# A change to a kernel

A Trainium2 kernel in raw Bass. Each change is traced through the code before it is run; then its result is given, and at the end why.

## The inputs

The reference program's inputs, by name, type and shape:

~~~text
L0_attn_x: float32 [4, 512, 128]
L0_attn_wq: float32 [1024, 128]
L0_attn_bq: float32 [1024]
L0_attn_wk: float32 [1024, 128]
L0_attn_bk: float32 [1024]
L0_attn_wv: float32 [1024, 128]
L0_attn_bv: float32 [1024]
L0_attn_wo: float32 [128, 1024]
L0_attn_bo: float32 [128]
L0_ffn_keys: float32 [16, 128]
L0_ffn_w1: float32 [16, 512, 128]
L0_ffn_b1: float32 [16, 512]
L0_ffn_w2: float32 [16, 128, 512]
L0_ffn_b2: float32 [16, 128]
L0_ffn_rw: float32 [16, 128]
L0_ffn_rb: float32 [16]
L0_c: float32 [4, 128]
L0_wmod: float32 [128, 768]
~~~

## The kernel

This version passes the check below. Parts that the changes do not touch are left out, as marked.

~~~python
import concourse.bass as bass
from concourse import mybir
from contextlib import ExitStack
B, S, E = 4, 512, 128
H, DH = 16, 64
HP = H * DH // 128
TOK = B * S
NT = TOK // 128
QT = S // 128
NX, F, TOPK = 16, 512, 4
FT = F // 128
UNITS = HP * B
WS = 16.0
SCORE_SCALE = DH ** -0.5
EPS = 1e-5
NEG = -1.0e30
FAR = 3.0e38
def adaln_block(nc, x, c_t, wmod, w_qkv, b_qk, bv_t, wo_t, bo_rows, keys_t, rw_t, rb_row, w1_t, b1_t, w2_t, b2,
                cos_sin, causal, identity, out):
    f32, f16 = mybir.dt.float32, mybir.dt.float16
    ALU = mybir.AluOpType
    ACT = mybir.ActivationFunctionType
    AX = mybir.AxisListType
    ds = bass.ds
    with ExitStack() as ctx:
        def sb(name, shape, dt=f32):
            return ctx.enter_context(nc.sbuf_tensor(name, shape, dt))
        def sem(name):
            return ctx.enter_context(nc.semaphore(name))
        x_tok = sb("x_tok", [128, NT, E])
        big = sb("big", [128, UNITS * S])
        vo = big[:, :].rearrange("p (g b i d) -> p g b i d", g=HP, b=B, i=QT)
        w_raw = big[:, 0:3 * 1024]
        xn = big[:, UNITS * S - NT * E:UNITS * S].rearrange("p (t e) -> p t e", t=NT)
        h_f32 = sb("h_f32", [128, TOK])
        h_hi = sb("h_hi", [128, TOK], f16)
        h_lo = sb("h_lo", [128, TOK], f16)
        w_hi = sb("w_hi", [128, 3, 1024], f16)
        w_lo = sb("w_lo", [128, 3, 1024], f16)
# ... lines 40 to 48 left out
        wo_hi, wo_lo = (wo_halves[:, n * HP * E:(n + 1) * HP * E] for n in range(2))
        bo_b = sb("bo_b", [128, E])
        c_col = sb("c_col", [128, B])
        c_tmp = sb("c_tmp", [128, B])
# ... lines 53 to 55 left out
        mod_t = sb("mod_t", [128, 4, B])
        gate_a = sb("gate_a", [128, B, E])
        gate_b = sb("gate_b", [128, B, E])
        sign_t = sb("sign_t", [128, B, E])
# ... lines 60 to 79 left out
        ot_lo = [pt_sb[n // 2][n % 2][:, :].bitcast(f16)[:, S:2 * S] for n in range(4)]
        o_mid = [sb(f"o_mid{v}", [128, S]) for v in range(2)]
        h_sq = rot_c + rot_s
        k_t = sb("k_t", [128, NX])
# ... lines 84 to 102 left out
        def carve(cols, dt=f32):
            words = cols if dt == f32 else cols // 2
            ap = big[:, at[0]:at[0] + words]
            at[0] += words
            return ap if dt == f32 else ap.bitcast(dt)
# ... lines 108 to 116 left out
        bank = [ctx.enter_context(nc.psum_tensor(f"bank{n}", [128, 512], f32)) for n in range(8)]
        ld_c, ld_wm, ld_k, ld_b = sem("ld_c"), sem("ld_wm"), sem("ld_k"), sem("ld_b")
        consts, silu_e, silu_v, mod_mm, mod_ev = sem("consts"), sem("silu_e"), sem("silu_v"), sem("mod_mm"), sem("mod_ev")
        split_hi, split_lo = sem("split_hi"), sem("split_lo")
        dve_own = sem("dve_own")
        ln_var, ln_rstd, ln_xn, ln_tr, ln_f32, ln_hi, ln_lo = (sem(n) for n in (
            "ln_var", "ln_rstd", "ln_xn", "ln_tr", "ln_f32", "ln_hi", "ln_lo"))
        ld_x = [sem(f"ld_x{b}") for b in range(B)]
        v_mm, v_ev_a, v_ev_v = sem("v_mm"), sem("v_ev_a"), sem("v_ev_v")
        ld_wv, ld_wqk, ld_wo, ld_bv = sem("ld_wv"), sem("ld_wqk"), sem("ld_wo"), sem("ld_bv")
        bv_here, bvwo_mm, bo_done, wo_hi_done, wo_lo_done = (sem(n) for n in (
            "bv_here", "bvwo_mm", "bo_done", "wo_hi_done", "wo_lo_done"))
        gate_here = sem("gate_here")
        proj_mm, raw_done, bias_here, swapped, sin_done, cos_done, rot_sum, qk_hi_done, qk_lo_done = (sem(n) for n in (
            "proj_mm", "raw_done", "bias_here", "swapped", "sin_done", "cos_done", "rot_sum", "qk_hi_done", "qk_lo_done"))
        score_mm, masked, exp_done, pt_mm, pt_a, pt_b, pv_mm, o_ev = (sem(n) for n in (
            "score_mm", "masked", "exp_done", "pt_mm", "pt_a", "pt_b", "pv_mm", "o_ev"))
        ot_mm, wo_mm, wo_ev = sem("ot_mm"), sem("wo_mm"), sem("wo_ev")
        ot_hi_done, ot_lo_done = sem("ot_hi_done"), sem("ot_lo_done")
        sq_done, kw_done, logit_mm, logit_ev, shifted, gexp, gates_done, gt_mm, gt_ev, b2_mm, acc_set = (
            sem(n) for n in ("sq_done", "kw_done", "logit_mm", "logit_ev", "shifted", "gexp", "gates_done",
                             "gt_mm", "gt_ev", "b2_mm", "acc_set"))
        wx_ld = [sem("wx_ld0"), sem("wx_ld1")]
        wx_split, wx_own = sem("wx_split"), sem("wx_own")
        up_mm, gelu_done, g_hi_a, g_split, down_mm, weigh, acc_add = (sem(n) for n in (
            "up_mm", "gelu_done", "g_hi_a", "g_split", "down_mm", "weigh", "acc_add"))
        wx_hi_done, b1_here = sem("wx_hi_done"), sem("b1_here")
        o_ev_inv, kw_own, g_hi_v = sem("o_ev_inv"), sem("kw_own"), sem("g_hi_v")
        b2_ws, logit_c_mm, logit_c_done = sem("b2_ws"), sem("logit_c_mm"), sem("logit_c_done")
        fin, stored = sem("fin"), sem("stored")
        def before(hp, b, i, back):
            g = (b * QT + i) - back
            return (hp, g // QT, g % QT) if g >= 0 else (hp - 1, B + g // QT, g % QT)
        LAG = 3
        def ahead(hp, b):
            return (hp, b + 2) if b + 2 < B else (hp + 1, b + 2 - B)
        block = ctx.enter_context(nc.Block())
        @block.sync
        def _(sp):
            sp.dma_start(c_col[:, :], c_t).then_inc(ld_c, 16)
            for b in range(B):
                sp.dma_start(x_tok[:, b * QT:(b + 1) * QT, :],
                             x[b * S:(b + 1) * S, :].rearrange("(t p) e -> p t e", p=128)).then_inc(ld_x[b], 16)
                if b == 0:
                    sp.dma_start(ident[:, :], identity).then_inc(ld_wm, 16)
                    sp.dma_start(wm[:, :, :], wmod.rearrange("p (m e) -> p m e", m=6)).then_inc(ld_wm, 16)
            sp.dma_start(w_raw[:, 2048:3072], w_qkv[:, 2048:3072]).then_inc(ld_wv, 16)
            sp.dma_start(bv_col[:, :], bv_t).then_inc(ld_bv, 16)
            sp.dma_start(bo_b[:, :], bo_rows).then_inc(ld_bv, 16)
            sp.dma_start(wo_sb[:, :, :], wo_t.rearrange("p (g e) -> p g e", g=HP)).then_inc(ld_wo, 16)
            sp.dma_start(w_raw[:, 0:2048], w_qkv[:, 0:2048]).then_inc(ld_wqk, 16)
            sp.dma_start(rope[:, :, :], cos_sin).then_inc(ld_b, 16)
# ... lines 169 to 193 left out
        def _(pe):
            mm = nc.tensor.matmul
            def three(dst, a_hi, a_lo, b_hi, b_lo, first=True, last=True):
                mm(dst, a_hi, b_hi, start=first, stop=False)
                mm(dst, a_hi, b_lo, start=False, stop=False)
                return mm(dst, a_lo, b_hi, start=False, stop=last)
# ... lines 200 to 208 left out
            def ln_transposes(ln, b):
                pe.wait_ge(ln_xn, ln * B + b + 1)
                if ln == 1 and b:
                    pe.wait_ge(ln_f32, B + b)
                for i in range(QT):
                    last = nc.tensor.transpose(bank[6 if ln else 4 + b][:, i * 128:(i + 1) * 128],
                                               xn[:, b * QT + i, :], ident[:, :])
                last.then_inc(ln_tr, 1)
# ... lines 217 to 223 left out
            def project(hp, b, m):
                u = hp * B + b
                if m > 0 or not (isinstance(u, int) and u == 0):
                    pe.wait_ge(raw_done, u * 2 + m)
                toks = slice(b * S, (b + 1) * S)
                cols = ds(hp * 128, 128)
                three(bank[0][:, :], w_hi[:, m, cols], w_lo[:, m, cols], h_hi[:, toks], h_lo[:, toks]).then_inc(proj_mm, 1)
            pe.wait_ge(split_lo, 1)
            for b in range(B):
                pe.wait_ge(ln_lo, b + 1)
                for k in range(8):
                    i, part = k // 2, k % 2
# ... lines 236 to 245 left out
                    else:
                        pe.wait_ge(ln_f32, k - 3)
                    rows = slice(b * S + i * 128, b * S + (i + 1) * 128)
                    cols = slice(part * 512, part * 512 + 512)
                    three(bank[k][:, :], h_hi[:, rows], h_lo[:, rows], w_hi[:, 2, cols], w_lo[:, 2, cols]).then_inc(v_mm, 1)
                    if k == 3:
                        pe.wait_ge(split_lo, 3)
                        pe.wait_ge(v_ev_a, b * QT + 1)
                        project(0, b // 2, b % 2)
            def scores(hp, b, i):
# ... lines 256 to 263 left out
                for k, (q_part, k_part) in enumerate(parts):
                    for a in range(2):
                        rows = slice(a * 64, a * 64 + 64)
                        last = mm(bank[4 + (i % 2) * 2 + a][:, 0:n], q_part[0][v][rows, i * 128:(i + 1) * 128],
                                  k_part[1][v][rows, 0:n], start=k == 0, stop=k == 2)
                        if k == 2:
                            last.then_inc(score_mm, 1)
            def transposes(hp, b, i):
                u = hp * B + b
                g = u * QT + i
                for a in range(2):
                    pe.wait_ge(exp_done, g * 2 + (a + 1))
                    if i > 0 or not (isinstance(u, int) and u == 0):
                        pe.wait_ge((pt_a, pt_b)[a], g)
                    for j in range(i + 1):
                        last = nc.tensor.transpose(bank[2 + a][:, j * 128:(j + 1) * 128],
                                                   p_sb[i][a][:, j * 128:(j + 1) * 128], ident[:, :])
                    last.then_inc(pt_mm, 1)
# ... lines 282 to 295 left out
            def group(hp, first=False, final=False):
                for b in range(B):
                    for i in range(QT):
                        scores(hp, b, i)
                        if i % 2 == 0 and not (final and b >= B - 2):
                            project(*ahead(hp, b), i // 2)
                        if i == 1 and not (first and b == 0):
                            values(*before(hp, b, i, LAG + 2))
                        if not (first and b == 0 and i < LAG):
                            transposes(*before(hp, b, i, LAG))
                        if i > 0 and not (first and b == 0):
                            values(*before(hp, b, i, LAG + 1))
            pe.wait_ge(v_ev_a, NT)
            pe.wait_ge(v_ev_v, NT)
            group(0, first=True)
            with pe.Fori(1, HP - 1) as hp:
                group(hp)
            group(HP - 1, final=True)
            for i in range(QT - LAG, QT):
                transposes(HP - 1, B - 1, i)
                values(HP - 1, B - 1, i - 1)
            values(HP - 1, B - 1, QT - 1)
            pe.wait_ge(o_ev, UNITS)
            def out_transposes(n):
                b, hp = divmod(n, HP)
                if n >= 4:
                    pe.wait_ge(ot_lo_done, n - 3)
                for i in range(QT):
                    last = nc.tensor.transpose(bank[n % 4][:, i * 128:(i + 1) * 128], vo[:, hp, b, i, :], ident[:, :])
                last.then_inc(ot_mm, 1)
            def out_product(n):
                b, hp = divmod(n, HP)
                pe.wait_ge(wo_lo_done, 1)
                pe.wait_ge(ot_lo_done, n + 1)
                if hp == 0 and b >= 2:
                    pe.wait_ge(wo_ev, b - 1)
                for i in range(QT):
                    toks = slice(i * 128, (i + 1) * 128)
                    cols = slice(hp * E, (hp + 1) * E)
                    parts = ((ot_hi, wo_hi), (ot_hi, wo_lo), (ot_lo, wo_hi))
                    for k, (o_part, w_part) in enumerate(parts):
                        last = mm(bank[4 + b % 2][:, toks], o_part[n % 4][:, toks], w_part[:, cols],
                                  start=hp == 0 and i == 0 and k == 0, stop=hp == HP - 1 and k == 2, skip_group_check=True)
                last.then_inc(wo_mm, 1)
            def logits(b):
                pe.wait_ge(logit_c_done, 1)
                pe.wait_ge(ln_f32, B + b + 1)
                pe.wait_ge(sq_done, b + 1)
                for t in range(b * QT, (b + 1) * QT):
                    dst = bank[7][:, t * NX:(t + 1) * NX]
                    own = slice((t % QT) * 128, (t % QT + 1) * 128)
                    mm(dst, h_f32[:, t * 128:(t + 1) * 128], k_w[:, :], start=True, stop=False)
                    last = mm(dst, h_sq[b][:, own], minus[:, :], start=False, stop=True)
                last.then_inc(logit_mm, 1)
            def gate_transposes(b):
                pe.wait_ge(gates_done, b + 1)
                if b:
                    pe.wait_ge(gt_ev, b)
                for i in range(QT):
                    last = nc.tensor.transpose(bank[6][0:NX, i * 128:(i + 1) * 128], gates[:, b * QT + i, :], ident[:, :])
                last.then_inc(gt_mm, 1)
            def output_bias(b):
                pe.wait_ge(gt_ev, b + 1)
                if b:
                    pe.wait_ge(acc_set, b)
                else:
                    pe.wait_ge(b2_ws, 1)
                    pe.wait_ge(shifted, B)
                for i in range(QT):
                    t = b * QT + i
                    last = mm(bank[7][:, i * 128:(i + 1) * 128], gates_t[:, t * 128:(t + 1) * 128], b2_sb[:, :],
                              start=True, stop=True)
                last.then_inc(b2_mm, 1)
            for k in range(B):
                for j in range(HP):
                    if k == 0 and j == 3:
                        pe.wait_ge(kw_done, 1)
                        mm(bank[7][:, 0:NX], ones[:, :], k_neg[:, :], start=True, stop=False)
                        mm(bank[7][:, 0:NX], ones[0:1, :], rb_sb[0:1, :], start=False, stop=True).then_inc(logit_c_mm, 1)
                    out_transposes(k * HP + j)
                    if k or j >= 3:
                        out_product(k * HP + j - 3)
                    if j == 1 and k >= 2:
                        logits(k - 2)
                    if j == 6 and k:
                        ln_transposes(1, k - 1)
            for n in range(B * HP - 3, B * HP):
                out_product(n)
            logits(B - 2)
            def up(e, w, tb):
                n = e * B + tb
                toks = slice(tb * S, (tb + 1) * S)
                if tb == 0:
                    pe.wait_ge(wx_split, e + 1)
                for f in range(FT):
                    if not (isinstance(n, int) and n == 0):
                        pe.wait_ge(gelu_done, n * FT + (f + 1 - FT))
                    cols = slice(f * 128, (f + 1) * 128)
                    three(bank[f][:, :], wx_hi[w][:, cols], wx_lo[w][:, cols], h_hi[:, toks], h_lo[:, toks]).then_inc(up_mm, 1)
            def down(e, w, tb):
                n = e * B + tb
                v = tb % 2
                pe.wait_ge(g_split, n * FT + FT)
                pe.wait_ge(g_hi_a, n * 2 + 2)
                if not (isinstance(n, int) and n < 2):
                    pe.wait_ge(weigh, n - 1)
                for i in range(QT):
                    toks = slice(i * 128, (i + 1) * 128)
                    for f in range(FT):
                        cols = slice(F + f * 128, F + (f + 1) * 128)
                        last = three(bank[4 + v][:, toks], g_hi[v][f][:, toks], g_lo[v][f][:, toks],
                                     wx_hi[w][:, cols], wx_lo[w][:, cols], first=f == 0, last=f == FT - 1)
                last.then_inc(down_mm, 1)
            def expert_pair(pair, first=False):
                for w in range(2):
                    for tb in range(B):
# ... lines 412 to 414 left out
                        if first and w == 0:
                            pe.wait_ge(ln_lo, B + tb + 1)
                        up(pair * 2 + w, w, tb)
                        if first and n == 0:
# ... lines 419 to 433 left out
        def _(act):
            act.wait_ge(ld_c, 16)
            nc.scalar.activation(c_tmp[:, :], c_col[:, :], ACT.Exp, scale=-1.0).then_inc(silu_e, 1)
            act.wait_ge(ld_wv, 16)
            nc.scalar.activation(w_hi[:, 2, :], w_raw[:, 2048:3072], ACT.Copy, scale=WS).then_inc(split_hi, 1)
            for n, gate in enumerate((gate_a, gate_b)):
                act.wait_ge(mod_mm, n + 2)
                nc.scalar.activation(gate[:, :, :], bank[1 + n][:, :].rearrange("p (b e) -> p b e", b=B),
                                     ACT.Copy).then_inc(gate_here, 1)
            def ln_round(ln, b):
                act.wait_ge(ln_f32, ln * B + b + 1)
                toks = slice(b * S, (b + 1) * S)
                nc.scalar.activation(h_hi[:, toks], h_f32[:, toks], ACT.Copy).then_inc(ln_hi, 1)
            ln_round(0, 0)
            act.wait_ge(ld_wqk, 16)
            for m in range(2):
                nc.scalar.activation(w_hi[:, m, :], w_raw[:, m * 1024:(m + 1) * 1024], ACT.Copy, scale=WS).then_inc(split_hi, 1)
            for b in range(1, B):
                ln_round(0, b)
            def qk_round(hp, b, m):
                act.wait_ge(rot_sum, (hp * B + b) * 2 + (m + 1))
                nc.scalar.activation(qk_hi[m][b], rot[m][:, :], ACT.Copy).then_inc(qk_hi_done, 1)
            def fetch_bias(hp):
                nc.scalar.activation(bqk_now[:, :], bqk[:, :, ds(hp, 1)].squeeze(2), ACT.Copy).then_inc(bias_here, 1)
            def unscale(hp, b, m):
                u = hp * B + b
                act.wait_ge(bias_here, hp + 1)
                if not (isinstance(u, int) and u == 0):
                    act.wait_ge(rot_sum, u * 2 + (m - 1))
                act.wait_ge(proj_mm, u * 2 + (m + 1))
                nc.scalar.activation(raw[m][:, :], bank[0][:, :], ACT.Identity, bias=bqk_now[:, m:m + 1],
                                     scale=1.0 / WS).then_inc(raw_done, 1)
            def exps(hp, b, i):
                n = (i + 1) * 128
                for a in range(2):
                    k = 2 * i + a
                    act.wait_ge(masked, (hp * B + b) * 8 + (k + 1))
                    nc.scalar.activation(p_sb[i][a][:, 0:n], p_sb[i][a][:, 0:n], ACT.Exp,
                                         bias=row_max[b % 2][:, k:k + 1], scale=-1.0,
                                         accum_out=row_sum[b % 2][:, k:k + 1]).then_inc(exp_done, 1)
            def evacuate(hp, b, i):
                act.wait_ge(pt_mm, ((hp * B + b) * QT + i) * 2 + 1)
                n = (i + 1) * 128
                nc.scalar.activation(pt_sb[i % 2][0][:, 0:n], bank[2][:, 0:n], ACT.Copy).then_inc(pt_a, 1)
# ... lines 478 to 496 left out
            act.wait_ge(bvwo_mm, 1)
            nc.scalar.activation(wo_hi, wo_sb[:, :, :].rearrange("p g e -> p (g e)"), ACT.Copy, scale=WS).then_inc(wo_hi_done, 1)
            big_v = big[:, :].rearrange("p (g r) -> p g r", g=HP)
            for b in range(B):
                for i in range(QT):
                    act.wait_ge(split_lo, 3)
                    act.wait_ge(v_mm, b * 8 + 2 * i + 1)
                    nc.scalar.activation(big_v[:, 0:4, b * S + i * 128:b * S + (i + 1) * 128],
                                         bank[2 * i][:, :].rearrange("p (g d) -> p g d", g=4), ACT.Copy,
                                         scale=1.0 / WS).then_inc(v_ev_a, 1)
                    if i == 1:
                        unscale(0, b // 2, b % 2)
# ... lines 509 to 513 left out
            group(HP - 1, final=True)
            for i in range(QT - LAG, QT):
                evacuate(HP - 1, B - 1, i)
            def round_weights(e, w):
                act.wait_ge(wx_ld[w], (e - w) * 16 + 32)
                if not (isinstance(e, int) and e < 2):
                    act.wait_ge(down_mm, e * B - B)
                nc.scalar.activation(wx_hi[w], wx_raw[w], ACT.Copy, scale=WS).then_inc(wx_hi_done, 1)
            def square(b):
                act.wait_ge(ln_f32, B + b + 1)
                nc.scalar.activation(h_sq[b][:, :], h_f32[:, b * S:(b + 1) * S], ACT.Square).then_inc(sq_done, 1)
            def gate_exp(b):
                act.wait_ge(shifted, b + 1)
                tiles = gates[:, b * QT:(b + 1) * QT, :]
                nc.scalar.activation(tiles, tiles, ACT.Exp).then_inc(gexp, 1)
            round_weights(0, 0)
            for k in range(B):
                for j in range(HP):
                    n = k * HP + j
                    act.wait_ge(ot_mm, n + 1)
                    if n >= 4:
                        act.wait_ge(wo_mm, n - 3)
                    nc.scalar.activation(ot_hi[n % 4], bank[n % 4][:, :], ACT.Copy).then_inc(ot_hi_done, 1)
                    if j == 5 and k >= 2:
                        gate_exp(k - 2)
                        if k == B - 1:
                            nc.scalar.activation(c_tmp[:, :], c_col[:, :], ACT.Gelu)
                    if j == 7 and k:
                        square(k - 1)
                        ln_round(1, k - 1)
            def hidden(e, w, tb):
                n = e * B + tb
                v = tb % 2
                if tb == 0:
                    act.wait_ge(ld_k, 80)
                    nc.scalar.activation(b1_now[w][:, :], b1_sb[:, ds(e, 1), :].squeeze(1), ACT.Copy).then_inc(b1_here, 1)
                    act.wait_ge(b1_here, e + 1)
                for f in range(FT):
                    act.wait_ge(up_mm, n * FT + (f + 1))
                    if not (isinstance(n, int) and n < 2):
                        act.wait_ge(g_split, n * FT + (f + 1 - 2 * FT))
                    nc.scalar.activation(g_f32[v][f], bank[f][:, :], ACT.Gelu,
                                         bias=b1_now[w][:, f:f + 1], scale=1.0 / WS).then_inc(gelu_done, 1)
                for f in range(2):
                    act.wait_ge(gelu_done, n * FT + (f + 1))
                    if not (isinstance(n, int) and n < 2):
                        act.wait_ge(down_mm, n - 1)
# ... lines 561 to 581 left out
        def _(dve):
            own = [0]
            def step(ins):
                own[0] += 1
                ins.then_inc(dve_own, 1)
                dve.wait_ge(dve_own, own[0])
# ... lines 588 to 590 left out
            v.memset(half[:, :], -0.5).then_inc(consts, 1)
            v.memset(ws_col[:, :], WS).then_inc(consts, 1)
            v.memset(logit[:, :, NX:NX + 4], -FAR).then_inc(consts, 1)
            dve.wait_ge(ld_c, 16)
            dve.wait_ge(silu_e, 1)
            step(v.tensor_scalar_add(c_tmp[:, :], c_tmp[:, :], 1.0))
            step(v.reciprocal(c_tmp[:, :], c_tmp[:, :]))
            step(v.tensor_tensor(silu_c[:, :], c_col[:, :], c_tmp[:, :], ALU.mult))
            v.tensor_copy(silu_b[:, :, :], silu_c[:, :].unsqueeze(2).broadcast_to([128, B, 128])).then_inc(silu_v, 1)
            def ln_statistics(ln, b):
                tiles = range(b * QT, (b + 1) * QT)
                for t in tiles:
                    v.bn_stats(stats[:, t, :], x_tok[:, t, :]).then_inc(dve_own, 1)
                own[0] += QT
                dve.wait_ge(dve_own, own[0])
                for t in tiles:
                    v.bn_aggr(mv[:, t, :], stats[:, t, :]).then_inc(dve_own, 1)
                own[0] += QT
                dve.wait_ge(dve_own, own[0])
                v.tensor_scalar_add(var_e[:, b * QT:(b + 1) * QT], mv[:, b * QT:(b + 1) * QT, 1], EPS).then_inc(ln_var, 1)
            def ln_normalise(ln, b):
                dve.wait_ge(ln_rstd, ln * B + b + 1)
                for t in range(b * QT, (b + 1) * QT):
                    last = v.tensor_scalar(xn[:, t, :], x_tok[:, t, :], mv[:, t, 0:1], rstd[:, t:t + 1],
                                           ALU.subtract, ALU.mult)
                last.then_inc(ln_xn, 1)
            def ln_modulate(ln, b):
                dve.wait_ge(ln_tr, ln * B + b + 1)
                v.tensor_scalar(h_f32[:, b * S:(b + 1) * S], bank[6 if ln else 4 + b][:, :], mod_t[:, 2 * ln + 1, b:b + 1],
                                mod_t[:, 2 * ln, b:b + 1], ALU.mult, ALU.add).then_inc(ln_f32, 1)
            def ln_low(ln, b):
                dve.wait_ge(ln_hi, ln * B + b + 1)
                toks = slice(b * S, (b + 1) * S)
                v.tensor_tensor(h_lo[:, toks], h_f32[:, toks], h_hi[:, toks], ALU.subtract).then_inc(ln_lo, 1)
            def weights_low(m):
                n = (m + 1) % 3
                dve.wait_ge(split_hi, n + 1)
                v.scalar_tensor_tensor(w_lo[:, m, :], w_raw[:, m * 1024:(m + 1) * 1024], WS, w_hi[:, m, :],
                                       ALU.mult, ALU.subtract).then_inc(split_lo, 1)
            for b in range(B):
                dve.wait_ge(ld_x[b], 16)
# ... lines 632 to 635 left out
            dve.wait_ge(ld_bv, 32)
            v.tensor_copy(bv_wide[:, :, :], bv_col[:, :].unsqueeze(2).broadcast_to([128, HP, 128])).then_inc(bv_here, 1)
            dve.wait_ge(mod_mm, 1)
            v.tensor_copy(mod_t[:, :, :], bank[0][:, 0:4 * B].rearrange("p (m b) -> p m b", m=4)).then_inc(mod_ev, 1)
# ... lines 640 to 644 left out
            weights_low(2)
            ln_low(0, 0)
            dve.wait_ge(bvwo_mm, 1)
            v.tensor_tensor(bo_b[:, :], bank[3][:, 0:E], bo_b[:, :], ALU.add).then_inc(bo_done, 1)
            for b in range(1, B):
                ln_modulate(0, b)
            weights_low(0)
            weights_low(1)
            for b in range(1, B):
                ln_low(0, b)
            dve.wait_ge(split_lo, 3)
            dve.wait_ge(ln_tr, B)
            neighbours = [p ^ 1 for p in range(32)]
            def rotate(hp, b, m):
                n = (hp * B + b) * 2 + m
                if not (isinstance(n, int) and n < 2):
                    dve.wait_ge(rot_sum, n - 1)
                dve.wait_ge(raw_done, n + 1)
                v.memset(waited[:, QT + m:QT + m + 1], 0.0)
                v.stream_shuffle(rot_s[m][:, :], raw[m][:, :], neighbours).then_inc(swapped, 1)
                dve.wait_ge(swapped, n + 1)
                v.tensor_tensor(rot_s[m][:, :], rot_s[m][:, :], rope[:, 1, :], ALU.mult).then_inc(sin_done, 1)
            def mask_and_max(hp, b, i):
                n = (i + 1) * 128
                dve.wait_ge(score_mm, (hp * B + b) * 8 + (2 * i + 2))
                v.memset(waited[:, i:i + 1], 0.0)
                for a in range(2):
                    k = 2 * i + a
                    v.tensor_tensor_reduce(out=p_sb[i][a][:, 0:n], in0=bank[4 + (i % 2) * 2 + a][:, 0:n],
                                           in1=mask[:, S - n:S], scale=-SCORE_SCALE, scalar=FAR, op0=ALU.add,
                                           op1=ALU.min, accum_out=row_max[b % 2][:, k:k + 1]).then_inc(masked, 1)
            def evacuate(hp, b, i):
                dve.wait_ge(pt_mm, ((hp * B + b) * QT + i) * 2 + 2)
                n = (i + 1) * 128
                v.tensor_copy(pt_sb[i % 2][1][:, 0:n], bank[3][:, 0:n]).then_inc(pt_b, 1)
            def invert(hp, b):
                u = hp * B + b
                dve.wait_ge(exp_done, u * 8 + 8)
                v.reciprocal(row_inv[:, :, :], row_sum[b % 2][:, :].rearrange("p (i a) -> p i a", a=2)).then_inc(o_ev_inv, 1)
            def output(hp, b):
                u = hp * B + b
                dve.wait_ge(o_ev_inv, u + 1)
                dve.wait_ge(pv_mm, u * 4 + 4)
                v.tensor_tensor(big[:, ds(hp * (B * S) + b * S, S)].rearrange("p (i a d) -> p i a d", i=QT, a=2),
                                bank[1][:, :].rearrange("p (i a d) -> p i a d", i=QT, a=2),
                                row_inv[:, :, :].unsqueeze(3).broadcast_to([128, QT, 2, DH]), ALU.mult).then_inc(o_ev, 1)
            def keep_size(gate):
                step(v.tensor_scalar(sign_t[:, :, :], gate[:, :, :], 0.0, 2.0, ALU.is_ge, ALU.mult))
                step(v.scalar_tensor_tensor(gate[:, :, :], gate[:, :, :], -1.0, gate[:, :, :], ALU.mult, ALU.max))
                step(v.tensor_scalar_max(gate[:, :, :], gate[:, :, :], 0.25))
                step(v.scalar_tensor_tensor(gate[:, :, :], sign_t[:, :, :], -1.0, gate[:, :, :], ALU.add, ALU.mult))
            def prepare(part):
                if part == 0:
                    dve.wait_ge(wo_hi_done, 1)
                    v.scalar_tensor_tensor(wo_lo, wo_sb[:, :, :].rearrange("p g e -> p (g e)"), WS, wo_hi,
                                           ALU.mult, ALU.subtract).then_inc(wo_lo_done, 1)
                elif part == 1:
                    dve.wait_ge(ld_k, 80)
                    v.scalar_tensor_tensor(k_w[:, :], k_t[:, :], 2.0, rw_sb[:, :], ALU.mult, ALU.add).then_inc(kw_own, 1)
                    v.scalar_tensor_tensor(k_neg[:, :], k_t[:, :], -1.0, k_t[:, :], ALU.mult, ALU.mult).then_inc(kw_done, 1)
                    v.tensor_scalar(b2_sb[:, :], b2_sb[:, :], WS, None, ALU.mult).then_inc(b2_ws, 1)
                else:
                    keep_size((gate_a, gate_b)[part - 2])
            def group(hp, first=False, final=False):
                for b in range(B):
# ... lines 710 to 718 left out
                            prepare((b - (B - 2)) * 2 + i // 2)
                        if not (first and b == 0 and i < LAG):
                            evacuate(*before(hp, b, i, LAG))
            big_v = big[:, :].rearrange("p (g r) -> p g r", g=HP)
            for b in range(B):
                for i in range(QT):
                    dve.wait_ge(v_mm, b * 8 + 2 * i + 2)
                    v.tensor_scalar(big_v[:, 4:8, b * S + i * 128:b * S + (i + 1) * 128],
                                    bank[2 * i + 1][:, :].rearrange("p (g d) -> p g d", g=4), 1.0 / WS, None,
                                    ALU.mult).then_inc(v_ev_v, 1)
                    if i == 2:
                        rotate(0, b // 2, b % 2)
            group(0, first=True)
            with dve.Fori(1, HP - 1) as hp:
                group(hp)
            group(HP - 1, final=True)
            output(HP - 1, B - 2)
            for i in range(QT - LAG, QT):
                evacuate(HP - 1, B - 1, i)
            invert(HP - 1, B - 1)
            output(HP - 1, B - 1)
            def add_attention(b):
                dve.wait_ge(wo_mm, (b + 1) * HP)
                mid = o_mid[b % 2][:, :].rearrange("p (i e) -> p i e", i=QT)
                every = [128, QT, E]
                tiles = x_tok[:, b * QT:(b + 1) * QT, :]
                step(v.scalar_tensor_tensor(mid, bank[4 + b % 2][:, :].rearrange("p (i e) -> p i e", i=QT),
                                            1.0 / WS, bo_b[:, :].unsqueeze(1).broadcast_to(every), ALU.mult, ALU.add))
                step(v.tensor_tensor(mid, mid, gate_a[:, b, :].unsqueeze(1).broadcast_to(every), ALU.mult))
                v.tensor_tensor(tiles, tiles, mid, ALU.add).then_inc(wo_ev, 1)
                dve.wait_ge(wo_ev, b + 1)
            def choose(b):
                tiles = slice(b * QT, (b + 1) * QT)
                each = range(b * QT, (b + 1) * QT)
                dve.wait_ge(logit_mm, b + 1)
                step(v.tensor_tensor(logit[:, tiles, 0:NX],
                                     bank[7][:, b * QT * NX:(b + 1) * QT * NX].rearrange("p (t x) -> p t x", t=QT),
                                     logit_c[:, :].unsqueeze(1).broadcast_to([128, QT, NX]), ALU.add))
                for t in each:
                    v.max(top[:, t, :], logit[:, t, 0:NX]).then_inc(dve_own, 1)
                own[0] += QT
                dve.wait_ge(dve_own, own[0])
                v.tensor_tensor(gates[:, tiles, :], logit[:, tiles, 0:NX], top[:, tiles, 0:1].broadcast_to([128, QT, NX]),
                                ALU.subtract).then_inc(shifted, 1)
                dve.wait_ge(shifted, b + 1)
                step(v.memset(top[:, tiles, TOPK:8], -FAR))
                for t in each:
                    v.match_replace(taken[:, t, :], top[:, t, :], logit[:, t, :], FAR).then_inc(dve_own, 1)
                own[0] += QT
                dve.wait_ge(dve_own, own[0])
                step(v.tensor_single_scalar(taken[:, tiles, 0:NX], taken[:, tiles, 0:NX], FAR, ALU.is_equal))
            def weights_of(b):
                tiles = slice(b * QT, (b + 1) * QT)
                part, total = gates[:, tiles, :], gsum[:, tiles]
                dve.wait_ge(gexp, b + 1)
                step(v.tensor_tensor(part, part, taken[:, tiles, 0:NX], ALU.mult))
                step(v.reduce_sum(total, part, AX.X))
                step(v.reciprocal(total, total))
                v.scalar_tensor_tensor(part, part, 1.0 / WS, total.unsqueeze(2).broadcast_to([128, QT, NX]),
                                       ALU.mult, ALU.mult).then_inc(gates_done, 1)
            for k in range(B + 1):
                for j in range(HP):
                    n = k * HP + j
                    if k < B:
                        dve.wait_ge(ot_mm, n + 1)
                        if n >= 4:
                            dve.wait_ge(wo_mm, n - 3)
                        dve.wait_ge(ot_hi_done, n + 1)
                        v.tensor_tensor(ot_lo[n % 4], bank[n % 4][:, :], ot_hi[n % 4], ALU.subtract).then_inc(ot_lo_done, 1)
                    if j == 5 and not k:
                        dve.wait_ge(logit_c_mm, 1)
                        v.tensor_copy(logit_c[:, :], bank[7][:, 0:NX]).then_inc(logit_c_done, 1)
                    if j == 2 and k:
                        add_attention(k - 1)
                        ln_statistics(1, k - 1)
                    if j == 4 and k:
                        ln_normalise(1, k - 1)
                    if j == 4 and k >= 2:
                        choose(k - 2)
                    if j == 6 and k:
                        ln_modulate(1, k - 1)
                    if j == 6 and 2 <= k < B:
                        weights_of(k - 2)
                    if j == HP - 1 and 0 < k < B:
                        ln_low(1, k - 1)
            def evacuate_gates(b):
                dve.wait_ge(gt_mm, b + 1)
                v.tensor_copy(gates_t[:, b * S:(b + 1) * S], bank[6][0:NX, :]).then_inc(gt_ev, 1)
            def start_sum(b):
                dve.wait_ge(b2_mm, b + 1)
                v.tensor_copy(acc[:, b * QT:(b + 1) * QT, :],
                              bank[7][:, :].rearrange("p (i e) -> p i e", i=QT)).then_inc(acc_set, 1)
            def hidden_split(e, tb):
                n = e * B + tb
                w = tb % 2
                if not (isinstance(n, int) and n < 2):
                    dve.wait_ge(down_mm, n - 1)
                for f in (2, 3, 0, 1):
                    if f < 2:
                        dve.wait_ge(g_hi_a, n * 2 + (f + 1))
                    else:
                        dve.wait_ge(gelu_done, n * FT + (f + 1))
                        v.tensor_copy(g_hi[w][f], g_f32[w][f]).then_inc(g_hi_v, 1)
                        dve.wait_ge(g_hi_v, n * 2 + (f - 1))
                    v.tensor_tensor(g_lo[w][f], g_f32[w][f], g_hi[w][f], ALU.subtract).then_inc(g_split, 1)
            def weigh_output(e, tb):
                n = e * B + tb
                dve.wait_ge(down_mm, n + 1)
                if not (isinstance(n, int) and n < 2):
                    dve.wait_ge(acc_add, n - 1)
                v.tensor_tensor(weighted[tb % 2].rearrange("p (i e) -> p i e", i=QT),
                                bank[4 + tb % 2][:, :].rearrange("p (i e) -> p i e", i=QT),
                                gates[:, tb * QT:(tb + 1) * QT, ds(e, 1)].broadcast_to([128, QT, E]),
                                ALU.mult).then_inc(weigh, 1)
            def expert(e):
                for tb in range(B):
                    n = e * B + tb if isinstance(e, int) else 2 * B
                    if 2 <= n < 2 + B:
                        evacuate_gates(n - 2)
                    hidden_split(e, tb)
                    if n == 0:
                        ln_low(1, B - 1)
                        choose(B - 1)
                    if n == 1:
                        weights_of(B - 2)
                        weights_of(B - 1)
                    if tb:
                        weigh_output(e, tb - 1)
                    elif n:
                        weigh_output(e - 1, B - 1)
                    if 2 <= n < 2 + B:
                        start_sum(n - 2)
            expert(0)
            expert(1)
            with dve.Fori(2, NX) as e:
                expert(e)
            weigh_output(NX - 1, B - 1)
            for b in range(B):
                tiles = acc[:, b * QT:(b + 1) * QT, :]
                dve.wait_ge(acc_add, B * (NX - 1) + b + 1)
                step(v.tensor_tensor(tiles, tiles, gate_b[:, b, :].unsqueeze(1).broadcast_to([128, QT, E]), ALU.mult))
                v.tensor_tensor(tiles, tiles, x_tok[:, b * QT:(b + 1) * QT, :], ALU.add).then_inc(fin, 1)
        @block.gpsimd
        def _(pool):
            g = nc.gpsimd
            def rsqrt(ln, b):
                tiles = slice(b * QT, (b + 1) * QT)
                pool.wait_ge(consts, 5)
                pool.wait_ge(ln_var, ln * B + b + 1)
                g.tensor_tensor(rstd[:, tiles], var_e[:, tiles], half[:, tiles], ALU.pow).then_inc(ln_rstd, 1)
            def rotated(hp, b, m):
                n = (hp * B + b) * 2 + m
                if not (isinstance(n, int) and n < 2):
                    pool.wait_ge(rot_sum, n - 1)
                pool.wait_ge(raw_done, n + 1)
                g.tensor_tensor(rot_c[m][:, :], raw[m][:, :], rope[:, 0, :], ALU.mult).then_inc(cos_done, 1)
                pool.wait_ge(cos_done, n + 1)
                pool.wait_ge(sin_done, n + 1)
                if not (isinstance(n, int) and n < 2):
                    pool.wait_ge(qk_lo_done, n - 1)
                g.tensor_tensor(rot[m][:, :], rot_c[m][:, :], rot_s[m][:, :], ALU.add).then_inc(rot_sum, 1)
                pool.wait_ge(qk_hi_done, n + 1)
                g.tensor_tensor(qk_lo[m][b], rot[m][:, :], qk_hi[m][b], ALU.subtract).then_inc(qk_lo_done, 1)
            for b in range(B):
                rsqrt(0, b)
            pool.wait_ge(ld_b, 48)
            for b in range(B):
                for m in range(2):
                    rotated(0, b, m)
            with pool.Fori(1, HP) as hp:
                for b in range(B):
                    for m in range(2):
                        rotated(hp, b, m)
            def split_weights(e, w):
                pool.wait_ge(consts, 5)
                if not (isinstance(e, int) and e == 0):
                    pool.wait_ge(wx_split, e)
                pool.wait_ge(wx_ld[w], (e - w) * 16 + 32)
                g.tensor_tensor(wx_f32, wx_raw[w], ws_col[:, 0:1].broadcast_to([128, 2 * F]), ALU.mult).then_inc(wx_own, 1)
                pool.wait_ge(wx_own, e + 1)
                pool.wait_ge(wx_hi_done, e + 1)
                g.tensor_tensor(wx_lo[w], wx_f32, wx_hi[w], ALU.subtract).then_inc(wx_split, 1)
            def gather(e, tb):
                n = e * B + tb
                pool.wait_ge(weigh, n + 1)
                part = acc[:, tb * QT:(tb + 1) * QT, :]
                g.tensor_tensor(part, part, weighted[tb % 2].rearrange("p (i e) -> p i e", i=QT), ALU.add).then_inc(acc_add, 1)
            split_weights(0, 0)
            for b in range(B):
                rsqrt(1, b)
            split_weights(1, 1)
            for tb in range(B):
                pool.wait_ge(acc_set, tb + 1)
                gather(0, tb)
            with pool.Fori(1, NX // 2) as pair:
                for w in range(2):
                    split_weights(pair * 2 + w, w)
                    for tb in range(B):
                        gather(pair * 2 + w - 1, tb)
            for tb in range(B):
                gather(NX - 1, tb)
_OUTS = [((TOK, E), 'float32')]
def kernel(**inputs):
    import numpy as np
    import concourse.bacc as bacc
    from concourse.bass_utils import run_bass_kernel_spmd
    def arr(name):
        return np.asarray(inputs[name])
    wq, wk, wv = arr("L0_attn_wq"), arr("L0_attn_wk"), arr("L0_attn_wv")
    bq, bk = arr("L0_attn_bq"), arr("L0_attn_bk")
    laid = {
        "x": arr("L0_attn_x").reshape(TOK, E),
        "c_t": arr("L0_c").T,
        "wmod": arr("L0_wmod"),
# ... lines 933 to 935 left out
        "wo_t": arr("L0_attn_wo").T.reshape(HP, 128, E).transpose(1, 0, 2).reshape(128, HP * E),
        "bo_rows": np.broadcast_to(arr("L0_attn_bo"), (128, E)),
        "keys_t": arr("L0_ffn_keys").T,
        "rw_t": arr("L0_ffn_rw").T,
# ... lines 940 to 956 left out
    for name, a in laid.items():
        a = np.ascontiguousarray(a)
        arrays[f"in_{name}"] = a
        aps[name] = nc.dram_tensor(f"in_{name}", a.shape, mybir.dt.from_np(a.dtype), kind="ExternalInput").ap()
    out = nc.dram_tensor("out_0", (TOK, E), mybir.dt.float32, kind="ExternalOutput").ap()
# ... lines 962 to 965 left out
~~~

## The check

Each version is built for the chip and then run in the instruction-level simulator with its race detector on. The run must end, and the outputs must be finite and agree with the reference within bounds. A version can fail by a data race, a semaphore race, a deadlock, NaN or inf, wrong values, a read of memory that it has not written, or a refusal by the build. The simulator fills memory that was never written with NaN and refuses most reads of bytes that still belong to an earlier tile. The race detector takes semaphore waits and drains, with what follows from them, as order. Queue order serves between TensorE's matmuls and transposes, except in the row-tile case below; on another engine it does not order a compute instruction's write after an earlier compute instruction's read, whatever the distance. It also counts as data races, when nothing orders them, two engines on one PSUM bank and 32-partition quadrant, reads included; two matmuls from different row tiles of one tiling mode into one bank and quadrant; and two Pool instructions in which different Q7 cores both read or both write the same 16 partitions, the cores being counted from each operand's start partition. A wait on an engine's compute instruction covers its earlier compute instructions. Most reads of SBUF or PSUM bytes last written under another tensor's name are refused, padding included.

## Change 1, to the kernel above

~~~diff
--- before.py
+++ after.py
@@ -793,7 +793,7 @@
                         ln_statistics(1, k - 1)
                     if j == 4 and k:
                         ln_normalise(1, k - 1)
-                    if j == 4 and k >= 2:
+                    if j == 4 and 2 <= k < B:
                         choose(k - 2)
                     if j == 6 and k:
                         ln_modulate(1, k - 1)
@@ -838,6 +838,7 @@
                     hidden_split(e, tb)
                     if n == 0:
                         ln_low(1, B - 1)
+                        choose(B - 2)
                         choose(B - 1)
                     if n == 1:
                         weights_of(B - 2)
~~~

### Trace

1. Inventory of the diff.
 - Hunk 1: the DVE guard becomes `if j == 4 and 2 <= k < B: choose(k - 2)`. The call `choose(2)` at k=4 goes. It touches bank 7, `logit_c`, `logit`, `top`, `taken`, `gates`, and semaphores `logit_mm`, `shifted`, `dve_own`.
 - Hunk 2: `choose(B - 2)` is added at n=0 in `expert(0)`, after `hidden_split(0, 0)` and `ln_low(1, B - 1)`, before `choose(B - 1)`. Same buffers.

2. Calls made, with B=4. In the loop k=2 gives `choose(0)`, k=3 gives `choose(1)`, and k=4 now gives none. `expert(0)` at tb=0 gives `choose(2)`, then `choose(3)`. Each batch is chosen once, in the same order. `expert(1)` starts at n=4, and the `Fori` body uses n=8, so neither repeats it.

3. Do the counts still match? `shifted` is raised in `choose` only, to 3 then 4, and `dve.wait_ge(shifted, b + 1)` agrees. `own[0]` is a Python counter advanced in emission order; `hidden_split` and `ln_low` do not use `dve_own`. These counts agree.

4. Are the later readers still behind it? `weights_of(2)` is at n=1 and reads `taken` and `gates` of tiles 8..11 after `gexp` 3. `choose(2)` has a `step` after its last write to `taken`, and `gexp` follows `shifted`. Operands are unchanged, so legality is unchanged too.

5. Could the delay of `shifted` 3 lock the queues? `gate_exp(2)` on ACT waits for it. The printed ACT loop calls only `gate_exp(0)` and `gate_exp(1)`; the other calls lie in lines 561 to 581, left out. If `gate_exp(2)` stood before `hidden(0, 0, 0)`, then `gelu_done` 4 would be behind `shifted` 3, which is behind `hidden_split(0, 0)`: a cycle. The warm-up `ACT.Gelu` on `c_tmp` after `gate_exp(1)`, and `weights_of(2)` standing beside `weights_of(3)` at n=1, favour a later place. The cycle is not shown.

6. Bank 7 next. `choose(2)` reads `bank[7][:, 128:192]` after `logit_mm` 3. PE writes columns 192:256 in `logits(3)`. Disjoint columns do not help: the Trainium skill's PSUM page says two engines on the same bank and quadrant collide whatever bytes they touch.

7. What kept `logits(3)` off the earlier read? `logits(3)` waits `ln_f32` B+4 = 8, made by `ln_modulate(1, 3)` at k=4, j=6. Before the change `choose(2)` stood at k=4, j=4, ahead of it on the same engine, and its bank read was also followed by `dve_own` waits. So `ln_f32` 8 covered that read. For the middle trip, `choose(1)` at k=3, j=4 still precedes `ln_modulate(1, 2)` at j=6, which makes `ln_f32` 7 for `logits(2)`. That pairing is intact.

8. After the change, `ln_f32` 8 rises in the loop, before `hidden_split(0, 0)`, hence before `choose(2)`. The other waits of `logits(3)` are `logit_c_done` 1 and `sq_done` 4; neither follows `choose(2)`. Nothing in `logits` itself holds PE back from bank 7 while `choose(2)` reads it.

9. Is the opposite order forced, with `logits(3)` finished before `choose(2)`? Its own wait is `logit_mm` 3, not 4. `hidden_split(0, 0)` waits `gelu_done` 4, hence `up_mm` 4, which covers PE work issued before `up(0, 0, 0)` ended. `ln_low(1, 3)` waits `ln_hi` 8 from ACT, which needs `ln_f32` 8 but no logits product in the printed code. So the order exists only if `logits(3)` is issued before `up(0, 0, 0)`.

10. The call to `logits(3)` is in the left-out lines of `expert_pair` or just before. Printed code ends the attention part with `logits(B - 2)`, and `if first and n == 0:` follows directly after `up(...)`, a natural spot for the last batch's products. From there or later, the PE write and the DVE read have no order. A place in lines 412 to 414 would close it.

11. Does `output_bias` add another hazard? It waits `shifted` B = 4, which follows `choose(2)` and `choose(3)`, so its bank 7 writes come after both reads.

12. Weighing: the lost cover of `ln_f32` over the bank 7 read is certain; its harm depends on the unseen place of `logits(3)`, most likely after `up(0, 0, 0)`. The ACT cycle of step 5 is less likely. The forecast is a PE write to bank 7 unordered with the DVE read in `choose(2)`, reported as a data race.

Verdict before the run: it fails with a data race (chance of passing: 17 in 100).

### Result

The version failed with a data race.

~~~text
PsumBankConflict: PSUM bank conflict (core 0): DVE READ(bank7) and the earlier PE WRITE(bank7) both use PSUM bank 7, partitions 0-31, and nothing orders them: the earlier instruction is PE instruction #2958 and engine DVE is only synchronized with PE instructions through #2938.
Prior Instruction I-2682 :  PE Matmult out=[dt.float32@bank7_set+240:[[512, 128], [1, 16]]] in=[dt.float32@minus_set:[[16, 128], [1, 16]], dt.float32@rot_s1_set+384:[[512, 128], [1, 128]]] start_tensor_calc=False stop_tensor_calc=True tile_size=(128, 128) tile_position=(0, 0)  update:S[logit_mm]++1
Current Instruction I-6641 : DVE TensorTensor wait:S[logit_mm]>=3 out=[dt.float32@logit_set+160:[[320, 128], [20, 4], [1, 16]]] in=[dt.float32@bank7_set+128:[[512, 128], [1, 64]], dt.float32@logit_c_set:[[16, 128], [0, 4], [1, 16]]] op=AluOpType.add  update:S[dve_own]++1
~~~

## Trying a fix

Steps 8 to 10 found this. The prior write at `bank7_set+240` is tile 15, the last product of `logits(3)`; the current read at `bank7_set+128` is `choose(2)`, synchronized only through PE #2938, not #2958. `logits(3)` must wait for `shifted` 3, raised after that read.

~~~diff
--- before.py
+++ after.py
@@ -342,4 +342,6 @@
                 pe.wait_ge(ln_f32, B + b + 1)
                 pe.wait_ge(sq_done, b + 1)
+                if b == B - 1:
+                    pe.wait_ge(shifted, b)
                 for t in range(b * QT, (b + 1) * QT):
                     dst = bank[7][:, t * NX:(t + 1) * NX]
~~~

`shifted` 3 follows the bank 7 read through `dve_own`, so no product of `logits(3)` can meet it. A deadlock is the new risk, but the message ties `choose(2)` to PE only through #2938, which comes before the new wait. The increment to 4 follows `logit_mm` 4, hence this wait, so the count is safe. The left-out ACT order of `gate_exp(2)` and `square(3)` adds no cycle; a hidden second fault remains possible. Chance of passing: 89 in 100.

The patched version passed the check.

The run confirms that the wait on `shifted` 3 orders the read before `logits(3)` and closes no cycle; the patched version was not run on a chip. The patch cures the fault and keeps `choose(2)` in `expert(0)`. It gives up overlap: PE's later work waits for `hidden_split(0, 0)`, `ln_low(1, 3)` and `choose(2)` up to `shifted`. A wait for `logit_mm` 4 in `choose(2)` is another place, untested.

## Why change 1 failed

The deciding rule, in the race detector's message and the Trainium skill's PSUM page, is that two engines may not use one bank and quadrant unordered. Before the change, `choose(2)` at k=4, j=4 finished its read before `ln_modulate(1, 3)` at j=6 could let `logits(3)` start. By that page a chip that overlaps them raises `PSUM_COLLISION` and the read mostly gets wrong data; overlap on a chip is not run.

The trace in hindsight. The forecast of the trace was right, and steps 6 to 8 decided it. Steps 5, 9 and 10 rested on left-out lines; step 10 guessed that `logits(3)` follows `up(0, 0, 0)`. The failing run bears that out, since DVE had passed `hidden_split(0, 0)`, and with it `up_mm` 4, without being synchronized with that product; the call itself is not printed. The ACT cycle of step 5 is excluded too: DVE reached `choose(2)`. The patched version passed with `choose(2)` in that same place.

To carry over. When a PSUM read moves later on its engine past an increment that another engine waits for before writing the same bank, check what else still holds that write back, even where the columns are disjoint.
